# A change to a kernel

A Trainium2 kernel in raw Bass. Each change is traced through the code before it is run; then its result is given, and at the end why.

## The inputs

From the reference program:

~~~python
kernel_name = 'mk_macaron_d2_jaxref_r8_d2c130'
~~~

The reference program's inputs, by name, type and shape:

~~~text
L0_attn_x: float32 [8, 512, 128]
L0_attn_W_in: float32 [400, 128]
L0_attn_conv_w: float32 [384, 4]
L0_attn_conv_b: float32 [384]
L0_attn_A_param: float32 [16]
L0_attn_dt_bias: float32 [16]
L0_attn_W_out: float32 [128, 128]
L0_ffn_w_gate: float32 [8, 128]
L0_ffn_W1: float32 [8, 128, 512]
L0_ffn_b1: float32 [8, 512]
L0_ffn_W2: float32 [8, 512, 128]
L0_ffn_b2: float32 [8, 128]
L1_attn_W_q: float32 [128, 128]
L1_attn_W_k: float32 [128, 128]
L1_attn_W_v: float32 [128, 128]
L1_ffn_wqkv: float32 [2, 128, 1536]
L1_ffn_q_scale: float32 [2, 64]
L1_ffn_k_scale: float32 [2, 64]
L1_ffn_wo: float32 [2, 512, 128]
L1_ffn_ln_g: float32 [2, 128]
L1_ffn_ln_b: float32 [2, 128]
L1_ffn_w1: float32 [2, 128, 682]
L1_ffn_b1: float32 [2, 682]
L1_ffn_w2: float32 [2, 341, 128]
L1_ffn_b2: float32 [2, 128]
~~~

## The kernel

This version passes the check below. Parts that the changes do not touch are left out, as marked.

~~~python
import math
from contextlib import ExitStack
import numpy as np
import concourse.bass as bass
from concourse import mybir
F32 = mybir.dt.float32
F32R = mybir.dt.float32r
BF16 = mybir.dt.bfloat16
ALU = mybir.AluOpType
ACT = mybir.ActivationFunctionType
AX = mybir.AxisListType
P = 128
# ... lines 13 to 23 left out
NHD = 8
DH = 64
# ... lines 26 to 34 left out
GROUP = 4
# ... lines 36 to 50 left out
START = 1
# ... lines 52 to 84 left out
def store_phase(nc, m, out):
    with Phase(nc) as c:
        xout = c.enter_context(nc.sbuf_tensor("out_tokens", [P, NB * TT, P], F32))
        turned = c.sem("out_turned")
# ... lines 89 to 93 left out
        def _(pe):
            for b in range(NB):
# ... lines 96 to 100 left out
                tr.then_inc(turned, 1)
        @block.scalar
        def _(act):
            for b in range(NB):
                act.wait_ge(turned, b + 1)
# ... lines 106 to 113 left out
class Norm:
    def __init__(self, nc, c, m, name, cb, vb, shift=False, switch=False, own=True):
# ... lines 116 to 120 left out
        self.taken, self.centred, self.squared = sem("taken"), sem("centred"), sem("squared")
# ... lines 122 to 127 left out
    def take(self, eng, n, src, b, after=None):
# ... lines 129 to 140 left out
    def square(self, act, n):
        act.wait_ge(self.centred, START + n + 1)
        act.wait_ge(self.varied, START + n)
        act.activation(self.sq[:], self.m.ps[:, self.cb, :], ACT.Square).then_inc(self.squared, 1)
    def variance(self, pe, n):
        pe.wait_ge(self.squared, START + n + 1)
# ... lines 147 to 160 left out
def held(nc, engine, table, lo, n, top):
    return nc.values_load_multi_w_load_instructions(
        table[0:1, bass.ds(lo, n)], engines=(engine,), min_val=0, max_val=top,
        skip_runtime_bounds_check_because="the table is made of counts that the shapes bound")[1]
def moe_phase(nc, m, app, w, route, x_sorted, y_tokens, x_in_hbm, consts):
    XB, UB, GB, YB = 0, [1, 2], [3, 4], [5, 6]
    TURNS, LB, PB, CB, BACK = 4, (4, 7), (5, 6), 6, (7, 0)
    ROUND = RING * GROUP
    NR, ODD = NTILE // ROUND, NTILE % ROUND
    ahead = lambda q, upto: q % GROUP == 1 and (upto == ROUND or q // GROUP + 1 < upto // GROUP)
# ... lines 171 to 177 left out
    with Phase(nc) as c:
# ... lines 179 to 189 left out
        x_turned, xh_done, split, up_done, biased = (sem(n) for n in ("x_turned", "xh_done", "split", "up_done", "biased"))
# ... lines 191 to 216 left out
        turned, kept, scored, meaned, squared, logged, deviated = (
            sem(n) for n in ("turned", "kept", "scored", "meaned", "squared", "logged", "deviated"))
# ... lines 219 to 222 left out
        first_done, summed, back, x_done = sem("first_done"), sem("summed"), sem("back"), sem("x_done")
# ... lines 224 to 246 left out
        def _(pe):
            def turn(b):
# ... lines 249 to 258 left out
                tr.then_inc(turned, 1)
# ... lines 260 to 283 left out
            def turn_x(i, k):
                pe.wait_ge(x_in[k % RING], START + 16 * GROUP * (i + k // RING + 1))
                pe.wait_ge(split, START + RING * i + k)
# ... lines 287 to 289 left out
            def up(i, q, e):
                if q % GROUP == 0:
                    pe.wait_ge(split, START + RING * i + q // GROUP + 1)
# ... lines 293 to 314 left out
            def round_of(i, first=False, upto=ROUND):
                es = held(nc, mybir.EngineType.PE, route.owner, ROUND * i, upto + GROUP, NE - 1)
                for q in range(upto):
                    up(i, q, es[q + GROUP])
                    if ahead(q, upto):
# ... lines 320 to 329 left out
            turn(0)
            turn(1)
            score(0)
            turn(2)
            score(1)
            turn(3)
# ... lines 336 to 340 left out
            turn(4)
            ranks(1)
            for b in range(NH_SEQ + 1, NB):
                turn(b)
# ... lines 345 to 363 left out
            pe.wait_ge(split, START + NTILE // GROUP)
            for n in range(NB):
                pe.wait_ge(summed, START + n + 1)
# ... lines 367 to 372 left out
        def _(act):
            def keep(b):
                if not first:
                    return
                act.wait_ge(turned, START + b + 1)
                act.activation(m.x[:, b * T:(b + 1) * T], m.ps[:, b % TURNS, :], ACT.Copy).then_inc(kept, 1)
            def deviations(b):
# ... lines 380 to 384 left out
                sq.then_inc(squared, 1)
            def scales(i):
                at = by_tile(*GROUPS[i])
                act.wait_ge(squared, START + GROUPS[i][1])
# ... lines 389 to 452 left out
            def round_of(i, first=False, upto=ROUND):
                for q in range(upto):
                    if ahead(q, upto):
# ... lines 456 to 476 left out
        def _(dve):
# ... lines 478 to 483 left out
            def means(b):
# ... lines 485 to 487 left out
                else:
                    dve.wait_ge(turned, START + b + 1)
                step(dve.tensor_reduce(sums[:, at], source(b), AX.X, ALU.add))
                dve.tensor_scalar(nmean[:, at], sums[:, at], -1.0 / P, None, ALU.mult).then_inc(meaned, 1)
            def gates(i):
# ... lines 493 to 497 left out
                step(dve.tensor_tensor(z, m.ps[:, LB[i % len(LB)], lo * TT * NE:hi * TT * NE].rearrange("p (t e) -> p t e", e=NE),
                                       rstd[:, by_tile(lo, hi)].unsqueeze(2).to_broadcast([P, n, NE]), ALU.mult))
                step(dve.tensor_reduce(peak[:, :n], z, AX.X, ALU.max))
                dve.tensor_tensor(z, z, peak[:, :n].unsqueeze(2).to_broadcast([P, n, NE]), ALU.subtract).then_inc(peeled, 1)
                dve.wait_ge(peeled, START + i + 1)
            def select(i):
# ... lines 504 to 507 left out
                order = m.order[:].unsqueeze(1).to_broadcast([P, n, NE])
                wide = lambda t: t.unsqueeze(2).to_broadcast([P, n, NE])
# ... lines 510 to 521 left out
            def shares():
# ... lines 523 to 525 left out
                step(dve.tensor_tensor(given, picked[:], weight[:].unsqueeze(1).to_broadcast([P, TOP, NB * TT, NE]), ALU.mult))
# ... lines 527 to 538 left out
            def positions(i):
# ... lines 540 to 543 left out
                step(dve.tensor_tensor(pos[:, :n, :], m.ps[:, PB[i % len(PB)], AT[i]:AT[i] + n * NE].rearrange("p (t e) -> p t e", e=NE),
                                       filled_to.unsqueeze(1).to_broadcast([P, n, NE]), ALU.add))
                step(dve.tensor_tensor(base[:, lo // NH_SEQ, :], m.ps[:, PB[i % len(PB)], AT[i] + n * NE:AT[i] + (n + 1) * NE], filled_to, ALU.add), False)
                step(dve.tensor_tensor(got[:, :, :n, :], picked[:, :, at, :], pos[:, :n, :].unsqueeze(1).to_broadcast([P, TOP, n, NE]),
# ... lines 548 to 559 left out
            def tables():
                flat = lambda t: t[:].rearrange("o h e -> o (h e)")
                tile_no = m.steps[0:1, CAP // P:CAP // P + LATE]
                def sum_to(lo, hi):
                    n = hi - lo
                    step(dve.tensor_tensor(prior[:, lo:hi], m.before[0:1].unsqueeze(1).to_broadcast([1, n, NE, NE]),
                                           tiles[:, lo:hi].unsqueeze(2).to_broadcast([1, n, NE, NE]), ALU.mult))
# ... lines 567 to 570 left out
                step(dve.tensor_tensor(over[:].rearrange("o h e s -> o (h e) s"),
                                       flat(filled).unsqueeze(2).to_broadcast([1, HALVES * NE, CAP // P]),
                                       m.steps[0:1, :CAP // P].unsqueeze(1).to_broadcast([1, HALVES * NE, CAP // P]), ALU.is_gt))
# ... lines 574 to 582 left out
                step(dve.tensor_tensor(past, ends[:].unsqueeze(2).to_broadcast([1, HALVES, LATE, NE]),
                                       tile_no.unsqueeze(1).unsqueeze(3).to_broadcast([1, HALVES, LATE, NE]), ALU.is_le))
                step(dve.tensor_reduce(owner[:], past, AX.X, ALU.add), False)
                step(dve.tensor_tensor(spent[:], past, vals[:].unsqueeze(2).to_broadcast([1, HALVES, LATE, NE]), ALU.mult))
                step(dve.tensor_reduce(skipped[:], spent[:], AX.X, ALU.add))
                step(dve.tensor_tensor(row[:], tile_no.unsqueeze(1).to_broadcast([1, HALVES, LATE]), skipped[:], ALU.subtract))
                step(dve.tensor_tensor(row[:, 1, :], row[:, 1, :], early[:, 0:1].to_broadcast([1, LATE]), ALU.add))
# ... lines 590 to 641 left out
            tables()
# ... lines 643 to 652 left out
            def keep_x(i, k):
                dve.wait_ge(xh_done, START + RING * i + k + 1)
                dve.tensor_copy(goal[:, bass.ds(ROUND * i + GROUP * k, GROUP)], xs[:, k % RING, :, P]).then_inc(aimed, 1)
                dve.tensor_tensor(xl[:, k % 2, :, :].rearrange("p t d -> p (t d)"), m.ps[:, XB, :],
                                  xh[:, k % 2, :, :].rearrange("p t d -> p (t d)"), ALU.subtract).then_inc(split, 1)
# ... lines 658 to 672 left out
            def round_of(i, first=False, upto=ROUND):
                es = held(nc, mybir.EngineType.DVE, route.owner, ROUND * i, upto + GROUP, NE - 1)
                for q in range(upto):
# ... lines 676 to 678 left out
                    if ahead(q, upto):
# ... lines 680 to 699 left out
            for n in range(NB):
# ... lines 701 to 705 left out
                sm.then_inc(summed, 1)
# ... lines 707 to 748 left out
        def _(sp):
# ... lines 750 to 767 left out
            if first:
# ... lines 769 to 775 left out
                sp.dma_start(w.b2[:], consts["b2_flat"].to_broadcast([P, NE * P])).then_inc(bias_in, 16)
                sp.dma_start(w.b1[:], consts["b1_flat"].to_broadcast([P, NE * T])).then_inc(bias_in, 16)
# ... lines 778 to 810 left out
def ssm_phase(nc, m, ins, route):
    with Phase(nc) as c:
# ... lines 813 to 928 left out
        def _(act):
# ... lines 930 to 939 left out
            def square(b):
                ln, n = way(b)
                ln.square(act, n)
# ... lines 943 to 945 left out
            square(0)
            square(1)
# ... lines 948 to 954 left out
            square(2)
            scale(2)
            square(3)
            decays(1)
            scale(3)
            for b in range(4, NB):
                square(b)
# ... lines 962 to 1056 left out
def entry_phase(nc, m, app):
    with Phase(nc) as c:
# ... lines 1059 to 1069 left out
        def _(act):
            act.preload_act_table_set(EXP_LN)
            for b in range(NB + 2):
                if b < NB:
                    lns[b % WAYS].square(act, b // WAYS)
# ... lines 1075 to 1080 left out
def gated_weights(nc, c, m):
# ... lines 1082 to 1085 left out
    for l in range(2):
# ... lines 1087 to 1092 left out
        w.tables = sb(f"tables{l}", [P, TT, 4, DH])
        ws.append(w)
    return ws
def gated_setup_phase(nc, m, ws, ins):
    WAYS, WB = 3, 0
    with Phase(nc) as c:
# ... lines 1099 to 1103 left out
        scales, lnw, b1 = sb("qk_scales", [P, 2, 4, DH]), sb("ln_w", [P, 2, 2]), sb("b1_raw", [P, 2, 2 * MC])
# ... lines 1105 to 1110 left out
        def _(sp):
# ... lines 1112 to 1117 left out
            for w in ws:
                sp.dma_start(w.tables[:], ins["rotary"]).then_inc(rest_in, 16)
# ... lines 1120 to 1128 left out
        def _(pool):
            def weights(l):
# ... lines 1131 to 1137 left out
                pool.tensor_tensor(w.tables[:], w.tables[:], scales[:, l, :, :].unsqueeze(1).to_broadcast([P, TT, 4, DH]),
# ... lines 1139 to 1145 left out
        def _(dve):
# ... lines 1147 to 1168 left out
            dve.tensor_tensor(w.tables[:], w.tables[:], scales[:, 0, :, :].unsqueeze(1).to_broadcast([P, TT, 4, DH]), ALU.mult).then_inc(steps[0], 1)
# ... lines 1170 to 1196 left out
        def _(act):
            act.preload_act_table_set(EXP_LN)
            for lo in range(0, NB, WAYS):
                for b in range(lo, min(lo + WAYS, NB)):
                    lns[b % WAYS].square(act, b // WAYS)
                for b in range(lo, min(lo + WAYS, NB)):
                    lns[b % WAYS].scale(act, b // WAYS)
def macaron_phase(nc, m, app, ws, route):
    A, K, S, O, V, F, G = 0, 1, 2, 4, 5, 6, 7
    NT = T // P
    NI = 2 * NB
    NU = NI * NT
# ... lines 1209 to 1211 left out
    live = lambda k: not isinstance(k, int) or 0 <= k < NU
    there = lambda j: not isinstance(j, int) or 0 <= j < NI
    with Phase(nc) as c:
# ... lines 1215 to 1220 left out
        turned = spare[:, :4 * T].rearrange("q (i k t) -> q i k t", i=2, k=2)
        sums, squares = (spare[:, i * T:(i + 2) * T].rearrange("q (k t) -> q k t", k=2) for i in (4, 6))
        ss, rn, rc = sb("ss", [P, 2, NHD]), sb("rn", [P, 2, NHD]), sb("rc", [P, 2, NHD])
        qkn = sb("qkn", [P, 2, 2, T])
        qt, kt = sb("qt", [P, HP, P]), sb("kt", [P, HP, WIN + T])
        v, v_even = sb("v", [P, NT, NHD, DH]), sb("v_even", [P, NT, NHD, DH])
# ... lines 1227 to 1234 left out
        taken, hi_done, split = sem("taken"), sem("hi_done"), sem("split")
        qk_projected, v_projected = sem("qk_projected"), sem("v_projected")
        rotated, squared, added = sem("rotated"), sem("squared"), sem("added")
# ... lines 1238 to 1254 left out
        def _(pe):
            def project(k, j, t, lay, which):
                if not live(k):
# ... lines 1258 to 1261 left out
                if which == 2:
                    if t % 2 == 0:
                        pe.wait_ge(split, START + 2 * j + t // 2 + 1)
                    pe.wait_ge(v_kept, START + k)
                    if t == 2 and there(j - 2):
# ... lines 1267 to 1269 left out
                if isinstance(k, int) and k == 1:
                    pe.wait_ge(rotated, START + 1)
                if live(k - 2):
                    pe.wait_ge((qt_kept, kt_kept)[which], START + k - 1)
                mm3(pe, m.ps[:, A + which, :], x, (w.h[:, which, :], w.l[:, which, :])).then_inc(qk_projected, 1)
            def turn_qk(k, t):
                if not live(k):
                    return
                if live(k + 1):
                    pe.wait_ge(rotated, START + k + 2)
                pe.wait_ge(normed, START + k + 1)
                for which, kept, done in ((1, kt_kept, k_turned), (0, qt_kept, q_turned)):
                    if not live(k + 1):
                        pe.wait_ge(kept, START + k)
                    for p in range(HP):
                        tr = pe.transpose(m.ps[:, A + which, p * P:(p + 1) * P], qkn[:, t % 2, which, p * P:(p + 1) * P], m.ident[:])
                    tr.then_inc(done, 1)
            def sims(n, t):
                if not live(n):
                    return
                pe.wait_ge(zeroed, START + 2)
                if live(n - 1):
# ... lines 1292 to 1297 left out
                for k in range(2):
                    for r in range(H2):
                        rows, at = slice(DH * r, DH * r + DH), slice(k * WIN, (k + 1) * WIN)
                        pe.matmul(m.ps[at, S + r, :], m.both_bf[rows, at], m.masks[rows, 0, :], start=True, stop=True)
                if t == 0:
                    for r in range(H2):
                        rows = slice(DH * r, DH * r + DH)
                        pe.matmul(m.ps[:WIN, S + r, :], m.both_bf[rows, :WIN], m.masks[rows, 1, :], start=False, stop=True,
                                  skip_group_check=True)
                for p in range(HP):
                    for k in range(2):
                        for r in range(H2):
                            rows = slice(DH * r, DH * r + DH)
# ... lines 1311 to 1315 left out
            def turn_probs(n, r):
                if not live(n):
# ... lines 1318 to 1322 left out
            def values(k, j, t):
                if not live(k):
# ... lines 1325 to 1330 left out
                for p in range(HP):
                    for half in range(2):
                        for r in range(H2):
                            cols = slice(p * P + half * WIN, p * P + (half + 1) * WIN)
                            mm = pe.matmul(m.ps[r * DH:(r + 1) * DH, O, cols], (v_even, v)[half][:, t, H2 * p + r, :],
                                           pts[:, r, cols], start=True, stop=True)
                mm.then_inc(pv_done, 1)
            def output(k, j, lay):
                if not live(k):
# ... lines 1340 to 1345 left out
            def centre(j):
                if not there(j):
                    return
                pe.wait_ge(f_taken, START + 2 * (j + 1))
                if there(j - 1):
                    pe.wait_ge(gated, START + MC * (j - 1) + 2)
                pe.matmul(m.ps[:, F, :], m.center[:], fs[:], start=True, stop=True).then_inc(f_centred, 1)
            def variance(j):
                if not there(j):
# ... lines 1355 to 1358 left out
            def up(j, lay, part, i, bank, sem_, count):
                if not there(j):
# ... lines 1361 to 1366 left out
            def down(j, lay):
                if not there(j):
# ... lines 1369 to 1371 left out
                if there(j + 1):
# ... lines 1373 to 1376 left out
            def item(i, lay=None):
                for t in range(NT):
                    n = i * NT + t
                    before = (i, t - 1) if t else (i - 1, NT - 1)
                    ahead = (i + (t + 3) // NT, (t + 3) % NT)
# ... lines 1382 to 1388 left out
                    project(n + 3, *ahead, lay, 2)
# ... lines 1390 to 1393 left out
                    project(n + 3, *ahead, lay, 1)
                    project(n + 3, *ahead, lay, 0)
# ... lines 1396 to 1415 left out
            for i in range(NI - 2, NI + 2):
                item(i)
        @block.scalar
        def _(act):
            def square(k):
                if not live(k):
                    return
                act.wait_ge(qk_projected, START + 2 * k + 2)
                act.wait_ge(ss_done, START + k)
                act.activation(squares[:], m.ps[:, A:A + 2, :], ACT.Square).then_inc(squared, 1)
            def scale(k):
                if not live(k):
                    return
                act.wait_ge(ss_done, START + k + 1)
                act.wait_ge(clipped, START + k)
                act.activation(rn[:], ss[:], ACT.Ln, bias=m.tiny[:, 0:1], scale=SS_SCALE).then_inc(ss_logged, 1)
                act.wait_ge(ss_logged, START + k + 1)
                act.activation(rn[:], rn[:], ACT.Exp, scale=-0.5, bias=m.unscale[:, 1:2]).then_inc(rn_done, 1)
            def keep_v(k, j, t):
                if not live(k):
                    return
                act.wait_ge(v_projected, START + k + 1)
                if live(k - NT):
                    act.wait_ge(pv_done, PV_BASE + k - NT + 1)
                    last, at = (j, t - 3) if t == 3 else (j - 1, t + 1)
                    act.wait_ge(v_copied[at], START + V_MOVES[at] * (last + 1))
                act.activation(v[:, t, :, :].rearrange("q h d -> q (h d)"), m.ps[:, V, :], ACT.Copy).then_inc(v_kept, 1)
            def keep_kt(k, t):
                if not live(k):
                    return
                act.wait_ge(k_turned, START + k + 1)
                if live(k - 3):
                    act.wait_ge(sim_done, START + k - 2)
                act.activation(kt[:, :, WIN + t * P:WIN + (t + 1) * P], m.ps[:, K, :].rearrange("q (p k) -> q p k", k=P),
                               ACT.Copy).then_inc(kt_kept, 1)
            def exps(k, r):
                if not live(k):
                    return
                act.wait_ge(maxed[r], START + k + 1)
                act.wait_ge(recip[r], START + k)
                for p in range(HP):
                    e = act.activation(probs[:, r, p, :], m.ps[:, S + r, p * P:(p + 1) * P], ACT.Exp,
                                       bias=nmax[:, r, p:p + 1], accum_out=psum[:, r, p:p + 1])
                e.then_inc(exped[r], 1)
            def keep_turned(k, r):
                if not live(k):
                    return
                act.wait_ge(pt_done[r], START + k + 1)
                act.wait_ge(pv_done, PV_BASE + k)
                act.activation(pts[:, r, :], m.ps[:, S + r, :], ACT.Copy).then_inc(pt_kept[r], 1)
            def f_square(j):
                if not there(j):
                    return
                act.wait_ge(f_centred, START + j + 1)
                act.wait_ge(f_varied, START + j)
                act.activation(fq[:], m.ps[:, F, :], ACT.Square).then_inc(f_squared, 1)
            def f_log(j):
                if not there(j):
                    return
                act.wait_ge(f_varied, START + j + 1)
                act.wait_ge(f_normed, START + j)
                act.activation(fr[:], m.ps[:, G, :], ACT.Ln, bias=m.eps[:, 0:1]).then_inc(f_logged, 1)
            def f_scale(j):
                if not there(j):
                    return
                act.wait_ge(f_logged, START + j + 1)
                act.activation(fr[:], fr[:], ACT.Exp, scale=-0.5).then_inc(f_scaled, 1)
            def gelu(j, lay, i):
                if not there(j):
                    return
                w = ws[layer(j, lay)]
                act.wait_ge(up_done, START + 2 * MC * j + i + 1)
                act.wait_ge(gated, START + MC * j)
                act.activation(gate[:width[i], i, :], m.ps[:width[i], (F, G, V)[i], :], ACT.Gelu,
                               bias=w.bias[:width[i], MC + i:MC + i + 1]).then_inc(gelued, 1)
            def item(i, lay=None):
                for t in range(NT):
                    n = i * NT + t
                    ahead = (i + (t + 3) // NT, (t + 3) % NT)
                    exps(n, 0)
# ... lines 1496 to 1504 stand in the diff
                        f_log(i - 1)
                    keep_v(n + 3, *ahead)
                    if t == 1:
                        f_scale(i - 1)
                    if t == 2:
                        for k in range(MC):
                            gelu(i - 1, lay, k)
                        if there(i - 1):
                            act.preload_act_table_set(EXP_LN)
                    exps(n + 1, 1)
                    keep_kt(n + 2, (t + 2) % NT)
            act.preload_act_table_set(EXP_LN)
            for i in range(-1, 2):
                item(i)
            with act.Fori(2, NB - 2) as i:
                item(i, 0)
            for i in range(NB - 2, NB + 2):
                item(i)
            with act.Fori(NB + 2, NI - 2) as i:
                item(i, 1)
            for i in range(NI - 2, NI + 2):
# ... lines 1526 to 1544 stand in the diff
                dve.wait_ge(squared, START + k + 1)
                dve.wait_ge(ss_logged, START + k)
                dve.tensor_reduce(ss[:], squares[:].rearrange("q k (h d) -> q k h d", d=DH), AX.X, ALU.add).then_inc(ss_done, 1)
            def clip(k):
                if not live(k):
                    return
                dve.wait_ge(rn_done, START + k + 1)
                dve.wait_ge(normed, START + k)
                dve.tensor_scalar(rc[:], rn[:], 1e12, None, ALU.min).then_inc(clipped, 1)
            def keep_qt(k):
                if not live(k):
                    return
                dve.wait_ge(q_turned, START + k + 1)
                dve.wait_ge(sim_done, START + k)
                dve.tensor_copy(qt[:].rearrange("q p k -> q (p k)"), m.ps[:, A, :]).then_inc(qt_kept, 1)
            def maxima(k, r):
                if not live(k):
                    return
                dve.wait_ge(sim_done, START + k + 1)
                dve.tensor_reduce(nmax[:, r, :], m.ps[:, S + r, :].rearrange("q (p k) -> q p k", k=P), AX.X, ALU.max,
                                  negate=True).then_inc(maxed[r], 1)
            def reciprocals(k, r):
                if not live(k):
                    return
                dve.wait_ge(exped[r], START + k + 1)
                dve.wait_ge(shared[r], START + k)
                dve.reciprocal(prec[:, r, :], psum[:, r, :]).then_inc(recip[r], 1)
            def keep_out(k):
                if not live(k):
                    return
                dve.wait_ge(pv_done, PV_BASE + k + 1)
                dve.wait_ge(y_done, START + k)
                dve.tensor_copy(ot[:].rearrange("q p k -> q (p k)"), m.ps[:, O, :]).then_inc(ot_kept, 1)
            def add_out(k, j, t, lay):
                if not live(k):
                    return
                cols = bass.ds(start_of(j, lay) + t * P, P)
                dve.wait_ge(y_done, START + k + 1)
                dve.tensor_tensor(m.u[:, cols], m.ps[:, O, :P], m.u[:, cols], ALU.add).then_inc(u_done, 1)
            def f_upper(j):
                if not there(j):
                    return
                dve.wait_ge(f_scaled, START + j + 1)
                dve.wait_ge(up_done, START + 2 * MC * j)
                dve.tensor_tensor(fh[:], m.ps[:, F, :], fr[:], ALU.mult).then_inc(f_upped, 1)
            def f_norm(j):
                if not there(j):
                    return
                dve.wait_ge(f_scaled, START + j + 1)
                dve.wait_ge(f_split, START + j)
                dve.tensor_tensor(fn[:], m.ps[:, F, :], fr[:], ALU.mult).then_inc(f_normed, 1)
            def product(j, lay, i):
                if not there(j):
                    return
                w = ws[layer(j, lay)]
                dve.wait_ge(up_done, START + 2 * MC * j + MC + i + 1)
                dve.wait_ge(gelued, START + MC * j + i + 1)
                dve.wait_ge(down_done, START + j)
                dve.scalar_tensor_tensor(out=prod[:width[i], i, :], in0=m.ps[:width[i], (F, G, F)[i], :],
                                         scalar=w.bias[:width[i], i:i + 1], in1=gate[:width[i], i, :],
                                         op0=ALU.add, op1=ALU.mult).then_inc(gated, 1)
            def f_add(j, lay):
                if not there(j):
                    return
                l = layer(j, lay)
                cols = bass.ds(start_of(j, lay), T)
                dve.wait_ge(down_done, START + j + 1)
                dve.scalar_tensor_tensor(out=m.u[:, cols], in0=m.ps[:, G, :], scalar=ws[l].b2[:, 0:1], in1=m.u[:, cols],
                                         op0=ALU.add, op1=ALU.add).then_inc(f_added, 1)
                if l == 1:
                    dve.wait_ge(f_added, START + j + 1)
                    dve.scalar_tensor_tensor(out=m.x[:, cols], in0=m.u[:, cols], scalar=0.5, in1=m.x[:, cols],
                                             op0=ALU.mult, op1=ALU.add).then_inc(x_done, 1)
            def item(i, lay=None):
                for t in range(NT):
                    n = i * NT + t
# ... lines 1621 to 1629 stand in the diff
                        product(i - 2, lay, 1)
                    if t == 2:
                        f_norm(i - 1)
                    if t == 3:
                        product(i - 1, lay, 0)
                    reciprocals(n, 0)
                    if t == 2:
                        f_upper(i - 1)
# ... lines 1638 to 1645 stand in the diff
            for i in range(-1, 2):
                item(i)
            with dve.Fori(2, NB - 2) as i:
                item(i, 0)
            for i in range(NB - 2, NB + 2):
                item(i)
            with dve.Fori(NB + 2, NI - 2) as i:
                item(i, 1)
            for i in range(NI - 2, NI + 2):
                item(i)
        @block.gpsimd
        def _(pool):
            def shifted(dst, sem_, j, lay):
                cols = start_of(j, lay)
                pool.tensor_copy(dst[:P // 2, :], m.u[:P // 2, bass.ds(cols, T)]).then_inc(sem_, 1)
                pool.tensor_copy(dst[P // 2:, 1:], m.u[P // 2:, bass.ds(cols, T - 1)]).then_inc(sem_, 1)
            def take(j, lay):
                if not there(j):
                    return
                pool.wait_ge(split, START + 2 * j)
                if layer(j, lay) == 1:
                    pool.wait_ge(f_added, START + j - NB + 1)
                shifted(hs, taken, j, lay)
                pool.wait_ge(taken, START + 2 * (j + 1))
            def await_upper(j, s):
                if not there(j):
                    return
                pool.wait_ge(taken, START + 2 * (j + 1))
                if there(j - 1):
                    pool.wait_ge(qk_projected, START + 2 * (NT * (j - 1) + 2 * (s + 1)))
            def upper(j, s):
                if not there(j):
                    return
                cols = slice(s * H2 * P, (s + 1) * H2 * P)
                pool.tensor_copy(hh[:, cols], hs[:, cols]).then_inc(hi_done, 1)
            def lower(j, s):
                if not there(j):
                    return
                cols = slice(s * H2 * P, (s + 1) * H2 * P)
                pool.wait_ge(hi_done, START + 2 * j + s + 1)
                pool.tensor_tensor(hl[:, cols], hs[:, cols], hh[:, cols], ALU.subtract).then_inc(split, 1)
            def f_lower(j):
                if not there(j):
                    return
                pool.wait_ge(f_upped, START + j + 1)
                pool.wait_ge(f_normed, START + j + 1)
                pool.tensor_tensor(fl[:], fn[:], fh[:], ALU.subtract).then_inc(f_split, 1)
            def f_take(j, lay):
                if not there(j):
                    return
                pool.wait_ge(u_done, START + NT * (j + 1))
                pool.wait_ge(f_centred, START + j)
                shifted(fs, f_taken, j, lay)
                pool.wait_ge(f_taken, START + 2 * (j + 1))
            def add(k):
                if not live(k):
                    return
                pool.wait_ge(rotated, START + k + 1)
                pool.wait_ge(normed, START + k)
                pool.tensor_tensor(sums[:], turned[:, 0, :, :], turned[:, 1, :, :], ALU.add).then_inc(added, 1)
            def norm(k, t):
                if not live(k):
                    return
                pool.wait_ge(clipped, START + k + 1)
                pool.wait_ge(added, START + k + 1)
                if live(k - 2):
                    pool.wait_ge(q_turned, START + k - 1)
                    pool.wait_ge(k_turned, START + k - 1)
                pool.tensor_tensor(qkn[:, t % 2, :, :].rearrange("q k (h d) -> q k h d", d=DH),
                                   sums[:].rearrange("q k (h d) -> q k h d", d=DH),
                                   rc[:].unsqueeze(3).to_broadcast([P, 2, NHD, DH]), ALU.mult).then_inc(normed, 1)
            def share(k, r):
                if not live(k):
                    return
# ... lines 1720 to 1731 stand in the diff
                    if t == 2:
                        upper(i + 1, 1)
                    share(n, 1)
                    if t == 3:
                        await_upper(i + 2, 0)
                    share(n, 0)
                    if t == 0:
                        lower(i + 1, 0)
                    if t == 1:
                        await_upper(i + 1, 1)
                    if t == 2:
# ... lines 1743 to 1761 stand in the diff
            for i in range(-2, 2):
                item(i)
            with pool.Fori(2, NB - 2) as i:
                item(i, 0)
            for i in range(NB - 2, NB + 2):
                item(i)
            with pool.Fori(NB + 2, NI - 2) as i:
                item(i, 1)
            for i in range(NI - 2, NI + 2):
                item(i)
        @block.sync
        def _(sp):
            def even(j, t):
                k = j * NT + t
                sp.wait_ge(v_kept, START + k + 1)
                sp.wait_ge(pv_done, PV_BASE + k - NT + 1)
                if t > 0:
                    sp.dma_start(v_even[:P // 2, t, :, :], v[P // 2:, t - 1, :, :]).then_inc(v_copied[t], 16)
                sp.dma_start(v_even[P // 2:, t, :, :], v[:P // 2, t, :, :]).then_inc(v_copied[t], 16)
            sp.wait_ge(zeroed, START + 2)
            with sp.Fori(0, NI) as j:
                for t in range(NT):
                    even(j, t)
            for t in range(NT):
                sp.wait_ge(v_copied[t], START + V_MOVES[t] * NI)
def global_phase(nc, m, ins):
    with Phase(nc) as c:
        sb = lambda n, s, d=F32: c.enter_context(nc.sbuf_tensor(f"glob_{n}", s, d))
        sem = lambda n: c.sem(f"glob_{n}")
        ln = Norm(nc, c, m, "glob_ln", 0, 1)
        raw = sb("raw", [P, 3, P])
        wh, wl = sb("wh", [P, 3, P], F32R), sb("wl", [P, 3, P], F32R)
        xh, xl = sb("xh", [P, T], F32R), sb("xl", [P, T], F32R)
        ones = sb("ones", [P, P])
        squares, rn, v = sb("squares", [P, 2, T]), sb("rn", [P, 2, T]), sb("v", [P, T])
        kn, kv, qn, feat = sb("kn", [P, T]), sb("kv", [P, T]), sb("qn", [P, T]), sb("feat", [P, 1])
        w_in, steps, hi_done, split, projected = sem("w_in"), sem("steps"), sem("hi_done"), sem("split"), sem("projected")
        squared, v_kept, ss_done, ss_logged, rn_done = sem("squared"), sem("v_kept"), sem("ss_done"), sem("ss_logged"), sem("rn_done")
        k_scaled, q_scaled, feated, x_done = sem("k_scaled"), sem("q_scaled"), sem("feated"), sem("x_done")
        block = c.block()
        Q, K, V, SS = 2, 3, 4, 5
        @block.sync
        def _(sp):
            sp.dma_start(raw[:], ins["qkv_global"]).then_inc(w_in, 16)
        @block.gpsimd
        def _(pool):
            ln.take(pool, 0, m.x, 0)
            ln.take(pool, 1, m.x, 1)
            with pool.Fori(0, NB) as b:
                ln.take(pool, b + 2, m.x, b + 2)
        @block.tensor
        def _(pe):
            ln.centre(pe, 0)
            ln.variance(pe, 0)
            ln.centre(pe, 1)
            with pe.Fori(0, NB) as b:
                ln.variance(pe, b + 1)
                pe.wait_ge(split, START + b + 1)
                for k in (1, 0, 2):
                    if k == Q - 2:
                        pe.wait_ge(q_scaled, START + b)
                    if k == K - 2:
                        pe.wait_ge(k_scaled, START + b)
                    if k == V - 2:
                        pe.wait_ge(v_kept, START + b)
                    mm3(pe, m.ps[:, Q + k, :], (wh[:, k, :], wl[:, k, :]), (xh[:], xl[:])).then_inc(projected, 1)
                ln.centre(pe, b + 2)
                for i in (1, 0):
                    pe.wait_ge(squared, START + 2 * b + 2 - i)
                    pe.wait_ge(ss_logged, START + 2 * b)
                    pe.matmul(m.ps[:, SS + i, :], ones[:], squares[:, i, :], start=True, stop=True).then_inc(ss_done, 1)
        @block.scalar
        def _(act):
            act.preload_act_table_set(EXP_LN)
            ln.square(act, 0)
            ln.scale(act, 0)
            ln.square(act, 1)
            with act.Fori(0, NB) as b:
                ln.scale(act, b + 1)
                for i in (1, 0):
                    act.wait_ge(projected, START + 3 * b + 2 - i)
                    act.wait_ge(ss_done, START + 2 * b)
                    act.activation(squares[:, i, :], m.ps[:, Q + i, :], ACT.Square).then_inc(squared, 1)
# ... lines 1845 to 1847 left out
                ln.square(act, b + 2)
# ... lines 1849 to 1858 left out
        def _(dve):
            def halves(n):
# ... lines 1861 to 1864 left out
                dve.tensor_tensor(xl[:], ln.out[:], xh[:], ALU.subtract).then_inc(split, 1)
# ... lines 1866 to 1870 left out
            with dve.Fori(0, NB) as b:
                dve.wait_ge(split, START + b + 1)
# ... lines 1873 to 1890 left out
def constants():
# ... lines 1892 to 1900 left out
    k["before"] = np.tile((e[None, :] < e[:, None]).astype(np.float32), (P, 1, 1))
# ... lines 1902 to 1920 left out
    half = np.arange(0, DH, 2, dtype=f32)
    inv = (1.0 / (f32(10000.0) ** (half / f32(DH)))).astype(f32)
    t = np.arange(T, dtype=f32)
    freqs = (t[:, None] * inv[None, :]).astype(f32)
    base = (half + f32(0.4 * DH)) / f32(1.4 * DH)
# ... lines 1926 to 1932 left out
    k["rotary"] = np.ascontiguousarray(np.stack(tab, 1).reshape(TT, P, 4, DH).transpose(1, 0, 2, 3).astype(f32))
# ... lines 1934 to 1940 left out
        m.eps, m.before = sb("eps", [P, 1]), sb("before", [P, NE, NE])
        m.ps = c.enter_context(nc.psum_tensor("banks", [P, 8, T], F32))
# ... lines 1943 to 1965 left out
def arrays(inp):
# ... lines 1967 to 1983 left out
    other = np.roll(np.arange(DH), DH // 2)
# ... lines 1985 to 2011 left out
~~~

## The check

Each version is built for the chip and then run in the instruction-level simulator with its race detector on. The run must end, and the outputs must be finite and agree with the reference within bounds. A version can fail by a data race, a semaphore race, a deadlock, NaN or inf, wrong values, a read of memory that it has not written, or a refusal by the build. The simulator fills memory that was never written with NaN and refuses most reads of bytes that still belong to an earlier tile.

## Change 1, to the kernel above

~~~diff
--- before.py
+++ after.py
@@ -1496,9 +1496,9 @@
                     if t == 1:
                         f_square(i - 1)
                     scale(n + 2)
-                    square(n + 3)
                     if t == 2 and there(i - 1):
                         act.preload_act_table_set(GELU)
+                    square(n + 3)
                     keep_turned(n, 1)
                     keep_turned(n, 0)
                     if t == 1:
@@ -1526,19 +1526,20 @@
                 item(i)
         @block.vector
         def _(dve):
-            def rotate(k, j, t, lay):
+            def rotate(k, j, t, lay, i):
                 if not live(k):
                     return
                 w = ws[layer(j, lay)]
-                dve.wait_ge(squared, START + k + 1)
-                dve.wait_ge(added, START + k)
-                for i in range(2):
-                    q = m.ps[:, A:A + 2, :].rearrange("q k (h s j) -> q k h s j", s=2, j=DH // 2)
-                    table = w.tables[:, t, i::2, :].rearrange("q k (s j) -> q k s j", s=2)
-                    turn = dve.tensor_tensor(turned[:, i, :, :].rearrange("q k (h s j) -> q k h s j", s=2, j=DH // 2),
-                                             q[:, :, :, ::-1, :] if i else q,
-                                             table.unsqueeze(2).to_broadcast([P, 2, NHD, 2, DH // 2]), ALU.mult)
-                turn.then_inc(rotated, 1)
+                if i == 0:
+                    dve.wait_ge(squared, START + k + 1)
+                    dve.wait_ge(added, START + k)
+                q = m.ps[:, A:A + 2, :].rearrange("q k (h s j) -> q k h s j", s=2, j=DH // 2)
+                table = w.tables[:, t, i::2, :].rearrange("q k (s j) -> q k s j", s=2)
+                turn = dve.tensor_tensor(turned[:, i, :, :].rearrange("q k (h s j) -> q k h s j", s=2, j=DH // 2),
+                                         q[:, :, :, ::-1, :] if i else q,
+                                         table.unsqueeze(2).to_broadcast([P, 2, NHD, 2, DH // 2]), ALU.mult)
+                if i == 1:
+                    turn.then_inc(rotated, 1)
             def norms(k):
                 if not live(k):
                     return
@@ -1621,9 +1622,9 @@
                     before = (i, t - 1) if t else (i - 1, NT - 1)
                     ahead = (i + (t + 3) // NT, (t + 3) % NT)
                     maxima(n, 0)
-                    keep_qt(n + 1)
                     norms(n + 2)
                     reciprocals(n, 1)
+                    keep_qt(n + 1)
                     if t == 0:
                         product(i - 2, lay, 2)
                     if t == 1:
@@ -1638,8 +1639,9 @@
                         f_add(i - 2, lay)
                     keep_out(n - 1)
                     clip(n + 2)
-                    rotate(n + 3, *ahead, lay)
+                    rotate(n + 3, *ahead, lay, 0)
                     add_out(n - 1, *before, lay)
+                    rotate(n + 3, *ahead, lay, 1)
                     maxima(n + 1, 1)
             dve.memset(v_even[:P // 2, 0, :, :], 0.0).then_inc(zeroed, 1)
             dve.memset(kt[:, :, :WIN], 0.0).then_inc(zeroed, 1)
@@ -1720,12 +1722,14 @@
                 pool.wait_ge(recip[r], START + k + 1)
                 pool.tensor_tensor(probs[:, r, :, :], probs[:, r, :, :], prec[:, r, :].unsqueeze(2).to_broadcast([P, HP, P]),
                                    ALU.mult).then_inc(shared[r], 1)
-            def settle(n):
+            def settle(n, summed):
                 if live(n):
                     pool.wait_ge(shared[0], START + n + 1)
                 if live(n + 2):
                     pool.wait_ge(added, START + n + 3)
                     pool.wait_ge(normed, START + n + 3)
+                if live(summed):
+                    pool.wait_ge(added, START + summed + 1)
             def item(i, lay=None):
                 for t in range(NT):
                     n = i * NT + t
@@ -1743,19 +1747,19 @@
                         f_lower(i - 1)
                         lower(i + 1, 1)
                     norm(n + 2, (t + 2) % NT)
-                    if t == 0 and there(i - 1):
-                        settle(n)
-                        if there(i + 1):
-                            pool.wait_ge(split, START + 2 * (i + 1) + 1)
-                        f_take(i - 1, lay)
                     if t == 2 and there(i + 2):
-                        settle(n)
+                        settle(n, n + 2)
                         if there(i - 1):
                             pool.wait_ge(f_split, START + i)
                         take(i + 2, lay)
                     if t == 3:
                         upper(i + 2, 0)
                     add(n + 3)
+                    if t == 0 and there(i - 1):
+                        settle(n, n + 3)
+                        if there(i + 1):
+                            pool.wait_ge(split, START + 2 * (i + 1) + 1)
+                        f_take(i - 1, lay)
             pool.memset(hs[P // 2:, 0:1], 0.0).then_inc(blanked, 1)
             pool.memset(fs[P // 2:, 0:1], 0.0).then_inc(blanked, 1)
             pool.wait_ge(blanked, START + 2)
~~~

### Trace

1. Hunks in order, all in `macaron_phase`.
 - ACT `item`: `square(n + 3)` goes after `act.preload_act_table_set(GELU)`. It reads banks 0-1, writes `squares` and increments `squared`.
 - DVE `rotate`: one call per `i`. Waits `squared`, `added` sit in part 0; `rotated` is incremented in part 1. It touches `turned[:, i]`, banks 0-1 and `w.tables`.
 - DVE `item`: `keep_qt(n + 1)` goes after `norms(n + 2)` and `reciprocals(n, 1)`. Touches bank 0, `qt`, `qt_kept`.
 - DVE `item`: `add_out(n - 1)` lands between the two rotate parts. Touches bank 4, `m.u`, `u_done`.
 - Pool `settle`: takes `summed`, with an extra wait on `added`.
 - Pool `item`: at t == 0 the `f_take(i - 1)` block goes after `add(n + 3)`; at t == 2 the call becomes `settle(n, n + 2)`.

2. ACT square. Does it still precede everything that needs it? At step n only the table load is now in front of it, and that load waits on no semaphore. `keep_turned(n, 1)` still follows. No wait order changes, so no cycle can arise here.

3. Is Square evaluated under the wrong table? At t == 2 `scale(n + 2)`, with Ln and Exp, still runs before the GELU load, and `exps(n + 1, 1)` runs after `preload_act_table_set(EXP_LN)`. Only Square crosses. The Trainium skill's ScalarE page says cheap functions are filler in every set, naming relu, copy, identity and abs; square appears with these in the 1-ULP row, though membership in the gelu set is not stated outright. It adds that a compiler back-end pass puts a load before every activation that needs one. A small doubt remains, mostly about cost.

4. Rotate values. Part 0 uses `i::2` from 0 with `q`, part 1 uses from 1 with the swapped halves. Both parts write their own `turned[:, i]`, as the loop did. Calls pass the same `k, j, t, lay`, and both return early when `k` is not live. For k = 0 (i = -1, t = 1) both parts run and `rotated` reaches START + 1. One increment per k remains, so all counts hold.

5. Can Pool still be reading `turned` when part 0 or 1 writes it? Part 0 waits `added, START + k`, meaning `add(k - 1)` has completed; part 1 is later on the same queue. `add(k)` waits `rotated, START + k + 1`, incremented by part 1. ACT/DVE queues are strict FIFO. Part 0 is followed by `add_out` and part 1, each a full DVE instruction, so part 0's write is farther ahead of the increment than before.

6. Banks 0-1. Who overwrites them while the longer rotate window is open? `turn_qk(k)` waits `rotated, START + k + 2`, which is part 1 of `rotate(k + 1)`. Project of k + 2 waits `qt_kept`/`kt_kept` at START + k + 1, the copies made after `turn_qk(k)`. For n = 10: project 13, square 13, rotate 13, `turn_qk(12)`, `keep_qt(12)`, project 14 after `keep_qt(12)`. The chain is intact. Square and rotate stay ordered by part 0's `squared` wait, so ACT and DVE never read those banks together.

7. Bank 4 and `m.u`. `add_out(n - 1)` waits `y_done, START + n`, and its position relative to `keep_out(n - 1)` is unchanged. It shares no buffer with either rotate part. No new race.

8. New dependency: `rotated` for n + 3 now needs `y_done` for n - 1. Could PE need `rotated` before it issues `output(n - 1)`? The only steady PE wait of this kind is `turn_qk(n + 2)`, which waits START + n + 4. A cycle would need `turn_qk(n + 2)` ahead of `output(n - 1)` on PE. Those `item` lines are left out. Printed constraints: ACT takes `keep_kt(n + 2)` as the last act of step n and DVE takes `keep_qt` of that k only in step n + 1, so `turn_qk(n + 2)` likely sits at the end of PE's step n or later, though a late copy does not force a late transpose. `add_out(n - 1)` is in DVE's step n, ahead of `maxima(n + 1, 1)`. This is consistent with output first, but is not proved.

9. The first trips of that edge: for n + 3 = 0..3, n - 1 is negative, so `add_out` returns and nothing is added. At n = 1, `rotate(4)` part 1 needs `output(0)`. The special `pe.wait_ge(rotated, START + 1)` at k == 1 concerns `rotate(0)`, at n = -3, with no output. At the tail, n + 3 ≥ NU makes rotate vanish.

10. `keep_qt(n + 1)` after `reciprocals(n, 1)`. Could the latter wait on something behind `keep_qt`? It waits `exped[1], START + n + 1`, from `exps(n, 1)` in ACT's step n - 1, and `shared[1], START + n`, from `share(n - 1, 1)` early in Pool's step n - 1. PE's `project(n + 3, ..., 1)` comes before `..., 0` and waits `kt_kept, START + n + 2`, whose `keep_kt(n + 1)` follows `exps(n, 1)` on ACT. So that exp was already needed before the Q project. `norms(n + 2)` needs `squared` for n + 2 and `ss_logged` from `scale(n + 1)`, both in ACT's step n - 1. No cycle appears through printed lines.

11. `f_take(i - 1)` behind `add(n + 3)`. Does PE issue something needed by the add only after `centre(i - 1)`? For i = 3, t = 0: n = 12. `f_take(2)` waits `u_done, START + 12`, that is `add_out(11)`. In the passing version that stood behind `rotate(15)` on DVE, which needs project 15. Hence `centre(2)` already had to follow project 15. The add needs `rotated` for 15 and `normed, START + 15`; `norm(14)` already stood before `f_take`. Rotate part 1 needs nothing past `add_out(11)`. The move creates no cycle.

12. `settle`. At t == 0, n = 12: `shared[0]` 13, `added` 15, `normed` 15, then `added` 16 for the new preceding add(15). At t == 2, n = 14: `settle(14, 16)` waits `added` START + 17, already waited for by the n + 2 clause. At i = NI, t = 0, no k is live and the waits vanish. At i = NI - 1, n + 3 = NU - 1 is live and add has run. With a register `i`, `live` is true for every such k. All targets are issued earlier on Pool, so none hangs.

13. Is `split, START + 2 * (i + 1) + 1` still reachable? `lower(i + 1, 0)` runs at t == 0 before it. Does anything overwrite what `f_take` reads later? `f_add(i - 1)` writes those `m.u` columns only after `down_done` for i - 1, which derives from `f_taken`. `fs` is guarded by `f_centred, START + j`. Later Pool work (`share` at t == 1) waits on nothing PE withholds until `f_square`.

14. Weighing. Data, counts and table use close, and the Pool move is implied safe by the old order. The riskiest new edge is `rotated` depending on `y_done` (step 8), a deadlock only if the unseen PE order places `turn_qk(n + 2)` before `output(n - 1)`. The late place of `keep_kt(n + 2)` points the other way. The riskiest moved access, part 0's write to `turned`, is closed by `dve.wait_ge(added, START + k)`. A pass is forecast, with deadlock as the runner-up.

Verdict before the run: it passes the check (chance of passing: 82 in 100).

### Result

The version passed the check. It also gave the right result on a Trainium2 chip.

## Why change 1 passed

A near version failed with a data race:

~~~text
RaceCondition: Serialization hazard (Pool instruction with Q7 core 4 reading SBUF partitions 64-79 then Pool instruction with Q7 core 0 reading SBUF partitions 64-79): the earlier instruction is Pool instruction #329 and engine Pool is only synchronized with Pool instructions through #328 when the current instruction issues; two Q7 cores both reading, or both writing, the same 16 SBUF partitions at the same time can corrupt data and hang the Pool engine (seen on trn2 hardware). Make the Pool engine wait for the earlier instruction's completion before it issues the current one.
Earlier instruction:
[cut]
~~~

From that version to this one:

~~~diff
--- before.py
+++ after.py
@@ -1723,5 +1723,5 @@
                 pool.tensor_tensor(probs[:, r, :, :], probs[:, r, :, :], prec[:, r, :].unsqueeze(2).to_broadcast([P, HP, P]),
                                    ALU.mult).then_inc(shared[r], 1)
-            def settle(n):
+            def settle(n, summed):
                 if live(n):
                     pool.wait_ge(shared[0], START + n + 1)
@@ -1729,4 +1729,6 @@
                     pool.wait_ge(added, START + n + 3)
                     pool.wait_ge(normed, START + n + 3)
+                if live(summed):
+                    pool.wait_ge(added, START + summed + 1)
             def item(i, lay=None):
                 for t in range(NT):
@@ -1747,5 +1749,5 @@
                     norm(n + 2, (t + 2) % NT)
                     if t == 2 and there(i + 2):
-                        settle(n)
+                        settle(n, n + 2)
                         if there(i - 1):
                             pool.wait_ge(f_split, START + i)
@@ -1755,5 +1757,5 @@
                     add(n + 3)
                     if t == 0 and there(i - 1):
-                        settle(n)
+                        settle(n, n + 3)
                         if there(i + 1):
                             pool.wait_ge(split, START + 2 * (i + 1) + 1)
~~~

The delicate place is the moved `f_take(i - 1, lay)`, now right behind `add(n + 3)`. `add` covers all 128 partitions from start 0, so Q7 core 4 reads 64-79. Inside `f_take`, `shifted` issues `pool.tensor_copy(dst[P // 2:, 1:], m.u[P // 2:, ...])`, which starts at 64, so core 0 reads 64-79.

The near version's `settle(n)` waited for `added` only up to `START + n + 3`, which `add(n + 2)` supplies, so `add(n + 3)` could still be running. At i = 3, t = 0, n = 12, that is START + 15, while `add(15)` raises `added` to START + 16. The message fits: core 4 then core 0, synchronised through #328 but not #329. The printed part does not name the operations. The only wait that the repair adds beyond those already there is the one for `add(n + 3)` at t == 0, and with it the fault is gone, so #329 is such an `add`.

Here `settle(n, n + 3)` reaches `pool.wait_ge(added, START + summed + 1)`, START + 16 in that trip. Before change 1, `f_take` stood ahead of `add(n + 3)`, so the newest `add` was `add(n + 2)`, which `settle(n)` covered.

The rule comes from the message: two cores must not both read the same 16 partitions without Pool waiting for the earlier instruction. The code supplies the start partitions. The version also gave the right result on a chip.

The trace in hindsight. Step 12 decided it in part: it recounted "`added` 16 for the new preceding add(15)" correctly, but tested the wait only for a hang. It never named the hazard of cores 4 and 0 on partitions 64-79, so the purpose of the new wait was missed, and step 14 ranked other risks highest. Step 14 is false where it says that "the Pool move is implied safe by the old order": the near version makes the same move and fails, because the old order speaks only to deadlock and not to the Q7 cores. Steps 8 and 14 rested on left-out PE lines; step 11 inferred their order from the earlier kernel, and step 13's remark on later Pool work was loosely argued. The pass settles the deadlock doubt of step 8 and, with the chip result, the table doubt of step 3 as to values, not cost, for this run.

To carry over. When a Pool instruction whose operands start at partition 64 is moved behind another Pool instruction that starts at 0, and both read, or both write, some of the same 16 partitions, check that a Pool wait with the right count, or an explicit drain, covers the completion of the newest such one in front, even if the two share no data.
